# A change to a kernel

A Trainium2 kernel in Tile for eight cores. Each change is traced through the code before it is run; then its result is given, and at the end why.

## The inputs

From the reference program:

~~~python
kernel_name = 'mk_adj_resnorm_d2_adj_r2_b83687'
~~~

The reference program's inputs, by name, type and shape, before any split over the cores:

~~~text
x: bfloat16 [16, 512, 128]
adj: bfloat16 [16, 512, 512]
L0_gnn_w_se: bfloat16 [3, 128]
L0_gnn_b_se: bfloat16 [3]
L0_gnn_conv1_w: bfloat16 [128, 128, 1]
L0_gnn_bn1_g: bfloat16 [128]
L0_gnn_bn1_b: bfloat16 [128]
L0_gnn_bn1_m: bfloat16 [128]
L0_gnn_bn1_v: bfloat16 [128]
L0_gnn_conv2_w: bfloat16 [128, 128, 17]
L0_gnn_bn2_g: bfloat16 [128]
L0_gnn_bn2_b: bfloat16 [128]
L0_gnn_bn2_m: bfloat16 [128]
L0_gnn_bn2_v: bfloat16 [128]
L0_gnn_w_msg: bfloat16 [128, 128]
L0_gnn_b_msg: bfloat16 [128]
L0_gnn_w_ih: bfloat16 [384, 256]
L0_gnn_b_ih: bfloat16 [384]
L0_gnn_w_hh: bfloat16 [384, 128]
L0_gnn_b_hh: bfloat16 [384]
L1_gnn_W: bfloat16 [128, 128]
L1_gnn_bW: bfloat16 [128]
L1_gnn_wai: bfloat16 [1, 128]
L1_gnn_bai: bfloat16 [1]
L1_gnn_waj: bfloat16 [1, 128]
L1_gnn_baj: bfloat16 [1]
~~~

## The kernel

This version passes the check below. Parts that the changes do not touch are left out, as marked.

~~~python
import concourse.tile as tile
from concourse import bass, mybir
from concourse.libnrt import ArmIdentity, fabric_of
AF = mybir.ActivationFunctionType
OP = mybir.AluOpType
ET = mybir.EngineType
BF = mybir.dt.bfloat16
I16 = mybir.dt.int16
F32 = mybir.dt.float32
F32R = mybir.dt.float32r
ALL = ("core_a", "core_b", "hbm")
NB, N, D, TAPS, PAD = 2, 512, 128, 17, 8
MASK_NEG, SINK_NEG = -9000000000000000.0, -1000000000.0
def input_shard_spec():
    return {"x": (ALL, None, None), "adj": (ALL, None, None)}
class Bank:
    def __init__(self, shape, dt, name):
        self.shape, self.dt, self.name = shape, dt, name
        self.users, self.ap, self.spare = 0, None, 0
class Step:
    def __init__(self, ways, reads, writes, bias, lag):
        self.tilt, self.hold, self.pick = 0, 0, -1
        self.ways, self.reads, self.writes, self.bias, self.lag = ways, reads, writes, bias, lag
        self.eng, self.cost, self.fn = ways[0]
        self.deps, self.succ = {}, []
        self.banks = [k for k in reads if isinstance(k, Bank)]
class Plan:
    LAT = {("PE", "PE"): 0, ("V", "V"): 127, ("A", "A"): 142, ("G", "G"): 98, ("G", "V"): 80, ("V", "G"): 190, ("V", "A"): 128,
           ("A", "V"): 152, ("A", "G"): 70, ("V", "PE"): 150, ("A", "PE"): 155}
    def __init__(self):
        self.steps, self.seen_w, self.seen_r, self.bias = [], {}, {}, 0
    def add(self, ways, reads=(), writes=(), lag=0):
        s = Step(ways, list(reads), list(writes), self.bias, lag)
        for k in s.reads:
            for w in self.seen_w.get(k, ()):
                s.deps[w] = True
        for k in s.writes:
            for r in self.seen_r.get(k, ()):
                s.deps[r] = True
            if isinstance(k, Bank):
                for w in self.seen_w.get(k, ()):
                    s.deps[w] = True
        for k in s.reads:
            self.seen_r.setdefault(k, []).append(s)
        for k in s.writes:
            if isinstance(k, Bank):
                self.seen_w[k] = [s]
                self.seen_r[k] = []
            else:
                self.seen_w.setdefault(k, []).append(s)
        for k in set(s.reads + s.writes):
            if isinstance(k, Bank):
                k.users += 1
        s.deps.pop(s, None)
        self.steps.append(s)
        return s
    def lat(self, a, b):
        return a.lag + self.LAT.get((a, b), 200 if a == "PE" else 170 if b == "PE" else 140)
    def order(self, arrivals, engine_free):
        steps = self.steps
        for s in steps:
            s.succ = []
        for s in steps:
            for d in s.deps:
                d.succ.append(s)
        for s in reversed(steps):
            s.rank = s.cost + max([s.lag + self.LAT.get((s.eng, t.eng), 150) + t.rank for t in s.succ], default=0)
        for s in steps:
            s.prio = s.rank + s.bias + s.tilt
            s.at = {}
            s.base = max([arrivals[k] for k in s.reads if k in arrivals], default=0)
            s.left = len(s.deps)
        left = {}
        for s in steps:
            for k in set(s.reads + s.writes):
                if isinstance(k, Bank):
                    left[k] = left.get(k, 0) + 1
        free_at, banks, where, ticks, reader = dict(engine_free), [0] * 8, {}, {}, {}
        todo = [s for s in steps if not s.left]
        out, end_all = [], 0
        while todo:
            best = None
            for s in todo:
                need = [k for k in s.writes if isinstance(k, Bank) and k not in where]
                t0 = 0
                if need:
                    ok = [b for b in banks if b is not None]
                    if len(ok) <= max(k.spare for k in need):
                        continue
                    t0 = min(ok)
                way = None
                for w in s.ways if s.pick < 0 else s.ways[s.pick:s.pick + 1]:
                    t = max(t0, s.base, s.at.get(w[0], 0), free_at[w[0]])
                    for k in s.banks:
                        if k in reader and reader[k][0] != w[0]:
                            t = max(t, reader[k][1] + 140)
                    if way is None or t + w[1] < way[0] + way[1][1]:
                        way = (t, w)
                key = (way[0] + s.hold, -s.prio)
                if best is None or key < best[0]:
                    best = (key, s, need, way)
            assert best, "no bank can be freed"
            _, s, need, (t, w) = best
            got = []
            for k in need:
                i = min((b, i) for i, b in enumerate(banks) if b is not None)[1]
                banks[i] = None
                where[k] = i
                got.append((k, i))
            cost = w[1]
            if w[0] == "PE":
                tick = int((t + 1906) // 3413)
                cost *= 1.0 if ticks.get(tick - 1, 0) > 1570 else 1.62
                ticks[tick] = ticks.get(tick, 0) + w[1]
            end = t + cost
            free_at[w[0]] = end
            for k in s.banks:
                if k not in reader or reader[k][1] < end:
                    reader[k] = (w[0], end)
            end_all = max(end_all, end)
            out.append((s, w, t, got))
            todo.remove(s)
            for u in s.succ:
                for x in u.ways:
                    u.at[x[0]] = max(u.at.get(x[0], 0), end + s.lag + self.LAT.get((w[0], x[0]), 200 if w[0] == "PE" else 170 if x[0] == "PE" else 140))
                u.left -= 1
                if not u.left:
                    todo.append(u)
            for k in set(s.reads + s.writes):
                if isinstance(k, Bank):
                    left[k] -= 1
                    if not left[k]:
                        banks[where[k]] = end + 190
        assert len(out) == len(steps), "unplaced steps"
        return end_all, out
    def emit(self, order, alloc):
        for s, w, t, got in order:
            for k, i in got:
                k.ap = alloc(k, i)
            w[2]()
GH = "nmpT{}"
YH = "n{}"
GATE = (0, 0)
ONE_S = (1, 1)
ADD_M = (1, 1)
HALF = (1, 1)
ON_PE = (0, 1)
BIAS_Z = (0, 1)
SPLIT_Y = (0, 0)
TILT = []
HOLD = []
PICK = []
GATHERS = [[(0, 4)], [(0, 2), (2, 4)]]
def kernel(tc, ins, outs):
    nc = tc.nc
    V, S, T, G = nc.vector, nc.scalar, nc.tensor, nc.gpsimd
    out = outs[0]
    PIECES = 3
    with tc.sbuf_pool(name="const", bufs=1) as cp, tc.psum_pool(name="banks", bufs=1) as pp:
        def const(shape, dt, name):
            return cp.tile(shape, dt, name=name)
        land = const([128, 8, NB, 512], BF, "land")
        with tc.collective(replica_groups=[list(range(8))], shared_outs=[land[:]], sems=PIECES) as cc, \
                tc.manual_schedule():
            body(tc, nc, V, S, T, G, ins, out, const, pp, land, cc)
def body(tc, nc, V, S, T, G, ins, out, const, pp, land, cc):
    idle = const([128, 512], BF, "idle")
    V.memset(idle[:], 0.0)
    ident = const([128, 128], BF, "ident")
    ones = const([128, 128], BF, "ones")
    V.memset(ones[:], 1.0)
    G.affine_select(out=ident[:], in_=ones[:], compare_op=OP.is_equal, fill=0.0, base=0,
                    pattern=[[-1, 128]], channel_multiplier=1)
    xN = const([128, NB, 4, D], BF, "xN")
    wse = const([3, D], BF, "wse")
    vB = const([4, D], BF, "vB")
    vD = const([4, D], BF, "vD")
    vC = const([9, D], BF, "vC")
    c1N = const([128, D], BF, "c1N")
    c2N = const([128, D * TAPS], BF, "c2N")
    adjN = const([128, NB, 4, N], BF, "adjN")
    wihN = const([128, 3, 2 * D], BF, "wihN")
    whhN = const([128, 3, D], BF, "whhN")
    wmN = const([128, D], BF, "wmN")
    WN = const([128, D], BF, "WN")
    bmrow = const([128, D], BF, "bmrow")
    bab = const([128, 2], BF, "bab")
    V.memset(bmrow[:], 0.0)
    V.memset(bab[:], 0.0)
    ld = nc.sync.dma_start
    bnv = ["bn1_v", "bn2_v", "bn1_g", "bn2_g", "bn1_m", "bn2_m", "bn1_b", "bn2_b"]
    def tokens(src):
        return src.rearrange("(h p k) d -> p h k d", h=2, k=2)
    def tiles(dst):
        return dst.rearrange("p (h k) d -> p h k d", h=2)
    def row(q, t, i, name):
        q(out=t[i:i + 1, :], in_=ins["L0_gnn_" + name][None, :])
    ld(out=tiles(xN[:, 0]), in_=tokens(ins["x"][0]))
    ld(out=wse[:], in_=ins["L0_gnn_w_se"][:, :])
    ld(out=tiles(xN[:, 1]), in_=tokens(ins["x"][1]))
    ld(out=tiles(adjN[:, 0]), in_=tokens(ins["adj"][0]))
    for i in range(3):
        row(ld, vB, i, bnv[i])
    row(G.dma_start, vB, 3, bnv[3])
    ld(out=c1N[:], in_=ins["L0_gnn_conv1_w"].rearrange("o i k -> o (i k)"))
    ld(out=c2N[:], in_=ins["L0_gnn_conv2_w"].rearrange("o i k -> o (i k)"))
    ld(out=wmN[:], in_=ins["L0_gnn_w_msg"][:, :])
    ld(out=bmrow[0:1], in_=ins["L0_gnn_b_msg"][None, :])
    ld(out=wihN[:], in_=ins["L0_gnn_w_ih"].rearrange("(g p) i -> p g i", p=128))
    ld(out=whhN[:], in_=ins["L0_gnn_w_hh"].rearrange("(g p) i -> p g i", p=128))
    ld(out=tiles(adjN[:, 1]), in_=tokens(ins["adj"][1]))
    ld(out=WN[:], in_=ins["L1_gnn_W"][:, :])
    for i in range(4):
        row(G.dma_start, vD, i, bnv[4 + i])
    nhalf = const([128, 4], F32, "nhalf")
    V.memset(nhalf[:], -0.5)
    warm = const([128, 4], F32, "warm")
    S.activation(warm[:], nhalf[:], AF.Exp)
    share = const([128, 128], BF, "share")
    V.memset(share[:], 1.0 / 128)
    root = const([128, 2], BF, "root")
    V.memset(root[0:64], 0.07177734375 / 64)
    V.memset(root[64:128], ((4e-5 * D) ** 0.5 - 0.07177734375) / 64)
    Wrep = const([128, 96], BF, "Wrep")
    V.memset(Wrep[:], 0.0)
    hpad = const([128, NB, 2, 266], BF, "hpad")
    V.memset(hpad[:, :, :, 0:4], 0.0)
    V.memset(hpad[:, :, :, 260:], 0.0)
    zS = [const([128, 4, 129], BF, f"zS{b}") for b in range(NB)]
    wide = [const([128, 4, N + 1], F32, f"wd{b}") for b in range(NB)]
    R = [const([96, 512], F32R, f"R{b}") for b in range(NB)]
    L = [const([96, 512], F32R, f"L{b}") for b in range(NB)]
    for b in range(NB):
        V.memset(zS[b][:, :, 128:129], 1.0)
        V.memset(wide[b][:, :, 512:513], -SINK_NEG)
        if not b:
            V.memset(R[b][32:64].bitcast(F32), -1.0)
            V.memset(L[b][0:32].bitcast(F32), -1.0)
    cen = const([128, 128], BF, "cen")
    cenm = const([128, 128], BF, "cenm")
    plan = Plan()
    def dcost(n, x=1.0):
        return 65 + n / 0.96 / x
    def acost(n, aps=0, sb=0):
        return (93 if sb else 51) + 0.833 * n + 93 * aps
    def dve(n, fn, r, w, x=1.0):
        plan.add([("V", dcost(n, x), fn)], r, w)
    def act(n, fn, r, w, aps=0, sb=0):
        plan.add([("A", acost(n, aps, sb), fn)], r, w)
    def pool(cost, fn, r, w, lag=0):
        plan.add([("G", cost, fn)], r, w, lag)
    def pe(n, fn, r, w):
        plan.add([("PE", 0.514 * n, fn)], r, w)
    def evac(n, dst, src, r, w, x=1.0):
        plan.add([("V", dcost(n, x), lambda: V.tensor_copy(dst, src())), ("A", acost(n), lambda: S.copy(dst, src()))], r, w)
    def either(n, fn, r, w, x=1.0):
        plan.add([("V", dcost(n, x), lambda: fn(V)), ("G", (2.2 if x > 1 else 2.4) * n + 30, lambda: fn(G))], r, w)
    def mm(bank, sub, lhsT, rhs, start, stop, n, r):
        pe(n, lambda: T.matmul(sub(bank.ap), lhsT=lhsT, rhs=rhs, start=start, stop=stop, skip_group_check=True),
           r, [bank])
    def load_vc():
        for k, (dst, src) in enumerate(((vC[0:3, :], ins["L0_gnn_b_ih"].rearrange("(g p) -> g p", p=128)),
                                        (vC[3:6, :], ins["L0_gnn_b_hh"].rearrange("(g p) -> g p", p=128)),
                                        (vC[6:7, :], ins["L1_gnn_wai"][:, :]), (vC[7:8, :], ins["L1_gnn_waj"][:, :]),
                                        (vC[8:9, :], ins["L1_gnn_bW"][None, :]), (bab[0:1, 0:1], ins["L1_gnn_bai"][None, :]),
                                        (bab[0:1, 1:2], ins["L1_gnn_baj"][None, :]))):
            pool(500, lambda dst=dst, src=src: G.dma_start(out=dst, in_=src), [], ["vC" if k < 5 else "bab"], 2000)
    def stay_warm():
        for k in range(4):
            p = Bank([128, 512], F32, f"warm{k}")
            p.spare = 2
            mm(p, whole, idle[:, 0:128], idle[:], True, True, 512, ["warm"])
    def warm_up():
        p = Bank([128, 512], F32, "warmps")
        for k in range(4):
            mm(p, whole, idle[:, 0:128], idle[:], True, True, 512, [])
    whole = lambda ap: ap[:]
    xT = [const([128, 512], BF, f"xT{b}") for b in range(NB)]
    msg = [const([128, 4, 128], BF, f"msg{b}") for b in range(NB)]
    wmT = const([128, 128], BF, "wmT")
    def tposes(bank, srcs, r, n=128, k=128):
        def go():
            for i, s in enumerate(srcs):
                T.transpose(bank.ap[:, i] if len(srcs) > 1 else bank.ap[:], s, ident[0:k, 0:k])
        pe(n * len(srcs), go, r, [bank])
    def x_front(b):
        p = Bank([128, 4, 128], BF, f"xTp{b}")
        tposes(p, [xN[:, b, j] for j in range(4)], [f"x{b}"])
        evac(512, xT[b][:], lambda: p.ap[:].rearrange("p j q -> p (j q)"), [p], [f"xT{b}"], 2)
    def wse_prep():
        p = Bank([128, 3], BF, "wsep")
        tposes(p, [wse[:]], ["wse"], 3, 3)
        dve(9, lambda: V.tensor_copy(Wrep[:].rearrange("c (k w) -> c k w", w=32)[:, :, 0:3],
                                     p.ap[:].unsqueeze(1).broadcast_to([128, 3, 3])), [p], ["Wrep"])
    def sim(b):
        p2 = Bank([96, 512], F32, f"SS{b}")
        if ONE_S[b]:
            p = p2
        else:
            p = Bank([64, 512], F32, f"S{b}")
            mm(p, whole, Wrep[:, 0:64], xT[b][:], True, True, 512, ["Wrep", f"xT{b}"])
        mm(p2, whole, Wrep[:], xT[b][:], True, True, 512, ["Wrep", f"xT{b}"])
        h = 0.5 ** 0.5
        act(512, lambda: S.activation(R[b][0:32], p.ap[0:32], AF.Square, scale=h), [p], [f"RL{b}"])
        act(512, lambda: S.activation(L[b][32:64], p.ap[32:64], AF.Square, scale=h), [p], [f"RL{b}"])
        evac(512, R[b][64:96], lambda: p2.ap[64:96], [p2], [f"RL{b}"])
        evac(512, L[b][64:96], lambda: p2.ap[64:96], [p2], [f"RL{b}"])
    def wm_prep():
        p = Bank([128, 128], BF, "wmp")
        tposes(p, [wmN[:]], ["wm"])
        evac(128, wmT[:], lambda: p.ap[:], [p], ["wmT"], 2)
    bmb = const([128, 128], BF, "bmb")
    def bm_prep():
        p = Bank([128, 128], F32, "bmp")
        mm(p, whole, ones[:], bmrow[:], True, True, 128, ["bm"])
        evac(128, bmb[:], lambda: p.ap[:], [p], ["bmb"])
    def message(b):
        p = Bank([128, 4, 128], F32, f"msgp{b}")
        def go():
            if not ADD_M[b]:
                T.matmul(p.ap[:], lhsT=ones[:], rhs=bmrow[:].unsqueeze(1).broadcast_to([128, 4, 128]),
                         start=True, stop=False, skip_group_check=True)
            for j in range(4):
                T.matmul(p.ap[:, j], lhsT=xT[b][:, 128 * j:128 * j + 128], rhs=wmT[:], start=(ADD_M[b] and j == 0),
                         stop=(j == 3), skip_group_check=True)
# ... lines 326 to 343 left out
                def go(i=i, pa=pa, h=h):
                    for j in range(4):
                        T.transpose(pa.ap[:, i, j], adjN[:, b, j].rearrange("p (h q k) -> p h k q", h=2, k=2)[:, h, i],
                                    ident[:])
# ... lines 348 to 390 left out
            def go(p=pw, k0=k0, kn=kn):
                for k in range(kn):
                    T.matmul(p.ap[:, k], lhsT=c2v[:, k0 + k], rhs=dg2[:], start=(k == 0), stop=True,
                             skip_group_check=True)
# ... lines 395 to 400 left out
    PARTS = [[(0, 256), (256, 512)] if HALF[b] else [(0, 512)] for b in range(NB)]
    def conv(b):
# ... lines 403 to 417 left out
        ue, to = [const([128, 256], F32, f"{nm}{b}") for nm in ("ue", "to")]
# ... lines 419 to 426 left out
        either(256, lambda o: o.tensor_tensor(hp(ve[:]), xk[:, 0], hp(ue[:]), OP.add), [f"ue{b}", f"xT{b}"], [f"ve{b}"])
        every = [f"xcT{b}{t}" for t in range(len(PARTS[b]))]
        plan.add([("V", dcost(256, 4) + 63, lambda: V.tensor_scalar(ck[:, 0], hp(ve[:]), bi[:, 1:2], 0.0, OP.add, OP.max)),
                  ("A", acost(256, 1, 1), lambda: S.activation(ck[:, 0], hp(ve[:]), AF.Relu, bias=bi[:, 1:2]))],
                 [f"ve{b}", "bi"], every)
        for t, (lo, hi) in enumerate(PARTS[b]):
            conv_part(b, t, lo // 2, hi // 2, mix, t2, vo, ck)
    def conv_part(b, t, lo, hi, mix, t2, vo, ck):
        n = hi - lo
        q = Bank([128, n], F32, f"cs{b}{t}")
        for a in range(9):
            lhsT, key = (wsum[:, a], "wsum") if a < 8 else (w2T[:, 16], "w2T4")
            mm(q, whole, lhsT, mix[:, a + lo:a + hi], a == 0, a == 8, n, [key, f"mix{b}"])
        dve(n + 64, lambda: V.scalar_tensor_tensor(vo[:, lo:hi], q.ap[:], bi[:, 1:2], t2[:, lo:hi], OP.add, OP.add),
            [q, "bi", f"t2{b}"], [f"vo{b}{t}"])
        dst = ck[:, 1, lo // 128:hi // 128]
        src = vo[:, lo:hi].rearrange("d (h p) -> d h p", p=128)
        plan.add([("V", dcost(n, 4), lambda: V.tensor_scalar(dst, src, 0.0, None, OP.max)),
                  ("A", acost(n, 0, 1), lambda: S.activation(dst, src, AF.Relu))], [f"vo{b}{t}"], [f"xcT{b}{t}"])
    wihT = const([128, 2, 3, 128], BF, "wihT")
    whhT = const([128, 3, 128], BF, "whhT")
    WT = const([128, 128], BF, "WT")
# ... lines 449 to 491 left out
        def go():
            T.matmul(p3.ap[:, 0:128], lhsT=bWrep[:], rhs=cen[:], start=True, stop=True, skip_group_check=True)
            T.matmul(p3.ap[:, 128:130], lhsT=bWrep[:], rhs=cb[:, 6:8], start=False, stop=False, skip_group_check=True)
            T.matmul(p3.ap[:, 128:130], lhsT=ones[:], rhs=bab[:], start=False, stop=True, skip_group_check=True)
# ... lines 496 to 502 left out
    SQ = float(D) ** 0.5
    def gru(b):
        tiles_ = [const([128, 512], BF, f"{nm}{b}") for nm in ("tr", "tz", "q", "zm", "w", "n", "e", "wq", "x3")]
        x3 = tiles_[-1]
        plan.add([("V", dcost(512, 4), lambda: V.tensor_scalar(x3[:], xT[b][:], 3.0, None, OP.mult)),
                  ("G", 1452, lambda: G.tensor_scalar(x3[:], xT[b][:], 3.0, None, OP.mult))], [f"xT{b}"], [f"x3{b}"])
        for t, (lo, hi) in enumerate(PARTS[b]):
            gru_part(b, t, lo, hi, *tiles_)
    def gru_part(b, u, lo, hi, tr, tz, q, zm, w, n, e, w0, x3):
        c, N_, B = slice(lo, hi), hi - lo, f"{b}{u}"
        for dst, name, g in ((tr, "r", 0), (tz, "z", 1)):
            p = Bank([128, N_], F32, f"{name}{B}")
# ... lines 515 to 529 left out
            def wpool():
                G.tensor_tensor(w0[:, c], tz[:, c], xT[b][:, c], OP.mult)
                G.tensor_tensor(w[:, c], w0[:, c], x3[:, c], OP.add)
# ... lines 533 to 548 left out
        for h in range(lo // 256, hi // 256):
            K = f"{b}{h}"
            py = Bank([128, 2, 129], F32, f"y{K}")
            for k, (src, key, wt) in enumerate(terms):
                def go(src=src, wt=wt, k=k, py=py, h=h):
                    for i in range(2):
                        c0 = 256 * h + 128 * i
                        T.matmul(py.ap[:, i, 0:128], lhsT=src[:, c0:c0 + 128], rhs=wt[:], start=(i == 0 and k == 0),
                                 stop=(k == len(terms) - 1), skip_group_check=True)
                    if not k:
                        T.matmul(py.ap[:, :, 128], lhsT=ones[:], rhs=root[:], start=False, stop=True,
                                 skip_group_check=True)
                pe(256 if k else 300, go, [key, "cen", "cenm", YH.format(B)] if k < len(terms) - 1 else [key], [py])
            ss, r = [const([128, 2], F32, f"{nm}{K}") for nm in ("ss", "rb")]
            for i in range(2):
                junk = const([128, 129], BF, f"junk{K}{i}")
                act(129, lambda i=i, junk=junk, ss=ss, py=py: S.activation(junk[:], py.ap[:, i], AF.Square, scale=1 / SQ,
                                                                          accum_out=ss[:, i:i + 1]), [py], [f"ss{K}"], 1)
            pool(664, lambda r=r, ss=ss: G.tensor_tensor(r[:], ss[:], nhalf[:, 0:2], OP.pow), [f"ss{K}"], [f"rb{K}"])
            def onact(h=h, r=r, py=py):
                for i in range(2):
                    S.activation(x1[b][:, 2 * h + i], py.ap[:, i, 0:128], AF.Copy, scale=r[:, i:i + 1])
            plan.add([("V", dcost(256), lambda h=h, r=r, py=py: V.tensor_tensor(
                          x1[b][:, 2 * h:2 * h + 2], py.ap[:, :, 0:128], r[:].unsqueeze(2).broadcast_to([128, 2, 128]), OP.mult)),
                      ("A", 2 * acost(128, 1), onact)], [py, f"rb{K}"], [f"x1{K}"])
            pt = Bank([128, 2, 128], BF, f"x1Tp{K}")
            tposes(pt, [x1[b][:, 2 * h + i] for i in range(2)], [f"x1{K}"])
            evac(256, x1T[b][:, 256 * h:256 * h + 256], lambda pt=pt: pt.ap[:].rearrange("p a b -> p (a b)"), [pt],
                 [f"x1T{b}{h}"], 2)
    negm = [const([128, 4, N], BF, f"negm{b}") for b in range(NB)]
    yo = [land[:, 0, b].rearrange("p (j d) -> p j d", j=4) for b in range(NB)]
    def mask(b):
        for j in range(4):
            plan.add([("G", 1880, lambda j=j: G.tensor_scalar(negm[b][:, j], adjN[:, b, j], 0.0, MASK_NEG, OP.is_le, OP.mult)),
                      ("V", dcost(512, 4), lambda j=j: V.tensor_scalar(negm[b][:, j], adjN[:, b, j], 0.0, MASK_NEG,
                                                                       OP.is_le, OP.mult))], [f"adj{b}"], [f"ng{b}{j}"])
    def attn(b):
        vjx, vix, cx, kj, ki, kc = vj8, vi8, C8, "vj8", "vi8", "C8"
        X1T = [f"x1T{b}0", f"x1T{b}1"]
        def natural(sub, lhsT, r, start, stop):
            for h in range(2):
                mm(sub, lambda ap, h=h: ap[:, 256 * h:256 * h + 256], lhsT,
                   x1T[b][:, 256 * h:256 * h + 256].rearrange("d (k p) -> d p k", k=2), start and not h, stop, 256,
                   r + ([f"x1T{b}{h}"] if start else X1T))
        ajb = Bank([128, 512], F32, f"ajb{b}")
        natural(ajb, vjx[:], [kj], True, True)
        ajS = const([128, 512], BF, f"ajS{b}")
        evac(512, ajS[:], lambda: ajb.ap[:], [ajb], [f"ajS{b}"])
        ajL = const([128, 512], BF, f"ajL{b}")
        if not ON_PE[b]:
            plan.add([("V", dcost(512, 4), lambda: V.tensor_scalar(ajL[:], ajS[:], 0.25, None, OP.mult)),
                      ("A", acost(512, 0, 1), lambda: S.activation(ajL[:], ajS[:], AF.Copy, scale=0.25)),
                      ("G", 1452, lambda: G.tensor_scalar(ajL[:], ajS[:], 0.25, None, OP.mult))], [f"ajS{b}"], [f"ajL{b}"])
        pai = Bank([128, 4], F32, f"ai{b}")
        def go():
            for j in range(4):
                T.matmul(pai.ap[:, j:j + 1], lhsT=x1T[b][:, 128 * j:128 * j + 128], rhs=vix[:], start=(j == 0),
                         stop=(j == 3), skip_group_check=True)
        pe(200, go, [ki] + X1T, [pai])
        ai = const([128, 4], F32, f"aiS{b}")
        dve(66, lambda: V.tensor_scalar(ai[:], pai.ap[:], cx[:], None, OP.add), [pai, kc], [f"ai{b}"])
        for h in range(2):
            pz = Bank([128, 2, 128], F32, f"zz{b}{h}")
            def goz(pz=pz, h=h):
                for j in range(2):
                    c0 = 256 * h + 128 * j
                    T.matmul(pz.ap[:, j], lhsT=x1T[b][:, c0:c0 + 128], rhs=WT[:], start=(j == 0),
                             stop=(j == 1), skip_group_check=True)
                if BIAS_Z[b]:
                    T.matmul(pz.ap[:], lhsT=share[:], rhs=bWb[:].unsqueeze(1).broadcast_to([128, 2, 128]), start=False,
                             stop=True, skip_group_check=True)
            pe(512 if BIAS_Z[b] else 256, goz, ["WT", f"x1T{b}{h}"] + ["bWb"] * BIAS_Z[b], [pz])
            zd = zS[b][:, 2 * h:2 * h + 2, 0:128]
            if BIAS_Z[b]:
                evac(256, zd, lambda pz=pz: pz.ap[:], [pz], [f"zS{b}"])
            else:
                dve(256, lambda pz=pz, zd=zd: V.tensor_tensor(zd, pz.ap[:], bWb[:].unsqueeze(1).broadcast_to([128, 2, 128]), OP.add),
                    [pz, "bWb"], [f"zS{b}"])
        for h in range(2):
            K = f"{b}{h}"
            mx, den, ss, rb = [const([128, 2], F32, f"{nm}{K}") for nm in ("mx", "den", "ssb", "rrb")]
            ws, sk = wide[b][:, 2 * h:2 * h + 2], const([128, 2, 514], BF, f"pr{K}")
            for i in range(2):
                j = 2 * h + i
                rl = const([128, 512], BF, f"rl{K}{i}")
                plan.add([("V", dcost(512, 4) + 63, lambda rl=rl, j=j: V.tensor_scalar(rl[:], ajS[:], ai[:, j:j + 1], 0.0, OP.add, OP.max)),
                          ("A", acost(512, 1, 1), lambda rl=rl, j=j: S.activation(rl[:], ajS[:], AF.Relu, bias=ai[:, j:j + 1])),
                          ("G", 1961, lambda rl=rl, j=j: G.tensor_scalar(rl[:], ajS[:], ai[:, j:j + 1], 0.0, OP.add, OP.max))],
                         [f"ajS{b}", f"ai{b}"], [f"rl{K}{i}"])
                if ON_PE[b]:
                    pm = Bank([128, 512], F32, f"pm{K}{i}")
                    pm.spare = 1
                    mm(pm, whole, ident[:], negm[b][:, j], True, False, 512, [f"ng{b}{j}"] + X1T)
                    natural(pm, vj2[:], ["vj2"], False, True)
                    key, low = pm, lambda pm=pm: pm.ap[:]
                else:
                    nm = const([128, 512], BF, f"nm{K}{i}")
                    either(512, lambda o, nm=nm, j=j: o.tensor_tensor(nm[:], negm[b][:, j], ajL[:], OP.add),
                           [f"ng{b}{j}", f"ajL{b}"], [f"nm{K}{i}"], 2)
                    key, low = f"nm{K}{i}", lambda nm=nm: nm[:]
                dve(524, lambda i=i, ws=ws, mx=mx, rl=rl, low=low: V.tensor_tensor_reduce(
                    ws[:, i, 0:512], rl[:], low(), scale=-1.0, scalar=-SINK_NEG, op0=OP.add, op1=OP.min,
                    accum_out=mx[:, i:i + 1]), [f"rl{K}{i}", key], [f"mx{K}{i}", f"w{K}{i}"])
                act(512, lambda i=i, ws=ws, mx=mx, sk=sk: S.activation(sk[:, i, 0:513], ws[:, i], AF.Exp, scale=-1.0,
                                                                           bias=mx[:, i:i + 1]),
                    [f"w{K}{i}", f"mx{K}{i}"], [f"pr{K}{i}"], 1, 1)
            po = Bank([128, 2, 129], F32, f"po{K}")
            pt = Bank([128, 2, 4, 128], BF, f"pt{K}")
            y = const([128, 2, 129], F32, f"y2{K}")
            for i in range(2):
                def gop(pr=sk[:, i, 0:512], pt=pt, i=i):
                    for jm in range(4):
                        T.transpose(pt.ap[:, i, jm], pr.rearrange("p (h q k) -> p h k q", h=2, k=2)[:, jm // 2, jm % 2], ident[:])
                pe(512, gop, [f"pr{K}{i}"], [pt])
                pT = const([128, 4, 128], BF, f"pT{K}{i}")
                evac(512, pT[:], lambda pt=pt, i=i: pt.ap[:, i], [pt], [f"pT{K}{i}"], 2)
                def gov(pT=pT, po=po, i=i):
                    for jm in range(4):
                        T.matmul(po.ap[:, i], lhsT=pT[:, jm], rhs=zS[b][:, jm], start=(i == 0 and jm == 0),
                                 stop=(jm == 3), skip_group_check=True)
                pe(516, gov, [f"pT{K}{i}", f"zS{b}"], [po])
            dve(8, lambda den=den, po=po, sk=sk: V.tensor_tensor(den[:], po.ap[:, :, 128], sk[:, :, 512], OP.add),
                [po, f"pr{K}0", f"pr{K}1"], [f"den{K}"])
            dve(8, lambda den=den, y=y: V.tensor_scalar(y[:, :, 128], den[:], (1e-5 * D) ** 0.5, None, OP.mult),
                [f"den{K}"], [f"dd{K}"])
            if SPLIT_Y[b]:
                dx = const([128, 2, 128], F32, f"dx{K}")
                either(256, lambda o, dx=dx, den=den, h=h: o.tensor_tensor(
                    dx[:], x1[b][:, 2 * h:2 * h + 2], den[:].unsqueeze(2).broadcast_to([128, 2, 128]), OP.mult),
                    [f"den{K}", f"x1{K}"], [f"dx{K}"])
                dve(256, lambda y=y, dx=dx, po=po: V.tensor_tensor(y[:, :, 0:128], po.ap[:, :, 0:128], dx[:], OP.add),
                    [po, f"dx{K}"], [f"y2{K}0", f"y2{K}1"])
            for i in range(2):
                j = 2 * h + i
                if not SPLIT_Y[b]:
                    dve(190, lambda y=y, i=i, j=j, po=po, den=den: V.scalar_tensor_tensor(
                        y[:, i, 0:128], x1[b][:, j], den[:, i:i + 1], po.ap[:, i, 0:128], OP.mult, OP.add),
                        [po, f"den{K}", f"x1{K}"], [f"y2{K}{i}"])
                junk = const([128, 129], F32, f"junkb{K}{i}")
                plan.add([("A", acost(129, 1, 1), lambda y=y, i=i, ss=ss, junk=junk: S.activation(
                               junk[:], y[:, i], AF.Square, scale=1 / SQ, accum_out=ss[:, i:i + 1])),
                          ("V", dcost(137), lambda y=y, i=i, ss=ss, junk=junk: V.tensor_tensor_reduce(
                               junk[:], y[:, i], y[:, i], scale=1.0 / D, scalar=0.0, op0=OP.mult, op1=OP.add,
                               accum_out=ss[:, i:i + 1]))], [f"y2{K}{i}", f"dd{K}"], [f"ss2{K}"])
            pool(664, lambda ss=ss, rb=rb: G.tensor_tensor(rb[:], ss[:], nhalf[:, 0:2], OP.pow), [f"ss2{K}"], [f"rrb{K}"])
            def yact(y=y, rb=rb, h=h):
                for i in range(2):
                    S.activation(yo[b][:, 2 * h + i], y[:, i, 0:128], AF.Copy, scale=rb[:, i:i + 1])
            plan.add([(e, c, lambda y=y, rb=rb, h=h, o=o: o.tensor_tensor(
                yo[b][:, 2 * h:2 * h + 2], y[:, :, 0:128], rb[:].unsqueeze(2).broadcast_to([128, 2, 128]), OP.mult))
                for e, c, o in (("V", 337, V), ("G", 570, G))] + [("A", 2 * acost(128, 1, 1), yact)],
                [f"rrb{K}", f"y2{K}0", f"y2{K}1"], [f"yo{K}"])
        for n, (lo, hi) in enumerate(GATHERS[b]):
            pool(400, lambda n=n, lo=lo, hi=hi: gather(b, lo, hi, n + sum(len(g) for g in GATHERS[:b])),
                 [f"yo{b}{h}" for h in range(2) if lo <= 2 * h < hi], [f"sent{b}{n}"], 2500)
            plan.add([("Q", 728 * (hi - lo), lambda: None)], [f"sent{b}{n}"], [f"stored{b}{n}"])
    def gather(b, lo, hi, piece):
        src = yo[b][:, lo:hi].rearrange("p j d -> p (j d)")
        lnd = land[:, :, b, D * lo:D * hi]
        dst = out.rearrange("(r b) (h p k) d -> b h p r (k d)", b=NB, h=2, k=2)[b]
        fab = fabric_of("TRN2")
        everyone = [ArmIdentity(k, n=128) for k in range(128)]
        by_logical = {a.logical: a for a in everyone}
        sem = cc.sems[piece]
        for arm in tc.SwitchCoreId(engines=[ET.Pool, ET.SP], n=128):
            rank = arm.logical % 8
            base = arm.logical - rank
            r0 = by_logical[base].pa
            mask = lambda a: fab.get_dma_mask(a.pa.rid, int(a.pa.se_id), r0.rid, int(r0.se_id))
            if rank:
                cc.remote_dma(lnd[:, rank], src, remote_sem=sem, pid=r0.pnc,
                              routing_id=r0.rid, dma_engine_mask=mask(arm))
            else:
                inc = sum(bin(mask(by_logical[base + r])).count("1") for r in range(1, 8))
                cc.wait_entry_barrier(synchronizes=[])
                cc.wait_inc(sem, inc, acquire=[lnd[:, 1:]])
                for h in range(lo // 2, hi // 2):
                    nc.sync.dma_start(out=dst[h], in_=land[:, :, b, 256 * h:256 * h + 256])
    warm_up()
    plan.bias = -20000
    plan.add([("V", 541, lambda: V.memset(R[1][32:64].bitcast(F32), -1.0)),
              ("G", 600, lambda: G.memset(R[1][32:64].bitcast(F32), -1.0))], [], ["RL1"])
    plan.add([("V", 541, lambda: V.memset(L[1][0:32].bitcast(F32), -1.0)),
              ("G", 600, lambda: G.memset(L[1][0:32].bitcast(F32), -1.0))], [], ["RL1"])
    for o, src, x, op, r, w in ((cen, ident, -1.0 / 128, OP.add, [], "cen"), (cenm, cen, -1.0, OP.mult, ["cen"], "cenm")):
        plan.add([("V", 103, lambda o=o, src=src, x=x, op=op: V.tensor_scalar(o[:], src[:], x, None, op)),
                  ("G", 420, lambda o=o, src=src, x=x, op=op: G.tensor_scalar(o[:], src[:], x, None, op))], r, [w])
    plan.bias = 30000
    for b in range(NB):
        x_front(b)
    wse_prep()
    wm_prep()
    if any(ADD_M):
        bm_prep()
    conv_prep()
    load_vc()
    gate_prep()
    attn_prep()
    for b in range(NB):
        plan.bias = 30000 * (1 - b)
        sim(b)
        message(b)
        nmp(b)
        conv(b)
        gru(b)
        plan.bias = 0 * (1 - b)
        mask(b)
        attn(b)
    plan.bias = -90000
    stay_warm()
    arrivals = dict(x0=2400, wse=2400, x1=3150, adj0=4750, vB=4780, c1=4980, c2=6750, wm=6950, bm=6950, wih=7550, whh=8100, adj1=9650, W=9850, warm=2400, vD=6800, vC=9900)
    engine_free = dict(V=2050, A=1500, G=4150, PE=550, Q=0)
    for s, t, h, k in zip(plan.steps, TILT, HOLD, PICK):
        s.tilt, s.hold, s.pick = t, h, k
    plan.arrv, plan.efv = arrivals, engine_free
    best = plan.order(arrivals, engine_free)
    plan.emit(best[1], lambda k, i: pp.tile(k.shape, k.dt, name=k.name, tag=f"bank{i}"))
    return best
~~~

## The check

Each version is built for the chip and then run in the instruction-level simulator with its race detector on. The run must end, and the outputs must be finite and agree with the reference within bounds. A version can fail by a data race, a semaphore race, a deadlock, NaN or inf, wrong values, a read of memory that it has not written, or a refusal by the build. The simulator fills memory that was never written with NaN and refuses most reads of bytes that still belong to an earlier tile. Tile gives a tile its slot at its first write; tiles of one tag take their slots in the order in which the code first writes them, while other ready work may be reordered; a deadlock over slots is found when the kernel is built.

## Change 1, to the kernel above

~~~diff
--- before.py
+++ after.py
@@ -147,20 +147,20 @@
 ON_PE = (0, 1)
 BIAS_Z = (0, 1)
 SPLIT_Y = (0, 0)
-TILT = []
-HOLD = []
-PICK = []
-GATHERS = [[(0, 4)], [(0, 2), (2, 4)]]
+TILT = [238251, 238579, 767972, 661070, 694934, 553851, 612187, 608256, 193334, 557079, 190911, 224678, 88343, 557315, 703310, 217568, 693206, 635018, 846810, 575004, 556629, 634520, 680816, 580270, 705788, 571911, 579500, 746376, 676322, 551605, 694467, 216830, 688925, 558888, 690686, 200571, 696912, 230332, 691797, 146487, 683791, 488872, 734687, 736636, 660981, 636988, 642881, 495502, 693794, 178717, 694596, 87169, 41002, 690964, 476520, 690127, 251251, 217652, 514125, 483839, 460871, 580867, 79450, 735684, 203327, 264469, 253815, 81115, 756018, 655943, 205543, 213202, 495093, 868693, 222599, 344470, 614635, 206153, 695008, 577040, 69717, 722822, 704397, 702143, 73139, 698415, 679674, 684537, 222219, 581178, 824383, 685071, 864542, 695547, 219984, 56885, 681448, 692701, 238896, 85982, 635703, 586513, 702955, 65038, 729345, 692215, 681114, 687151, 688764, 691635, 683424, 845562, 675293, 689544, 696040, 688220, 686516, 851032, 693290, 692540, 683521, 846266, 69795, 257051, 195732, 487961, 635885, 532780, 684161, 677537, 842967, 647030, 677541, 649443, 677891, 689617, 636249, 573274, 478303, 681927, 249302, 681921, 680856, 647317, 649525, 852811, 650698, 640245, 95138, 194097, 554649, 690340, 650403, 170930, 640785, 735082, 638266, 634577, 641869, 651017, 259233, 561693, 586190, 633883, 658052, 691871, 165476, 648049, 186372, 175681, 607240, 731242, 638746, 104396, 548446, 73208, 72440, 690969, 651839, 626487, 659368, 247957, 731546, 168400, 717960, 728602, 578516, 579632, 190554, 168311, 850567, 168651, 629242, 725389, 580396, 753028, 640028, 644604, 644662, 103770, 62610, 199369, 645732, 584281, 86818, 778480, 249709, 194843, 473299, 90939, 97799, 51727, 229578, 156059, 736920, 644241, 104195, 263239, 597032, 107732, 235216, 697468, 599696, 734642, 250799, 400842, 494124, 76682, 489686, 750025, 195783, 465679, 154141, 463449, 78593, 152743, 78464, 540845, 107037, 98199, 98177, 74684, 249755, 73375, 354210, 73795, 698447, 160766, 79772, 484724, 217481, 744896, 402962, 214457, 492948, 112425, 501529, 444592, 240522, 541029, 107030, 103447, 390211, 0, 0, 736320, 690191, 264870, 611134, 243113, 556624, 224948, 226097, 486381, 97631, 192055, 674418, 625750, 107564, 759654, 283705, 91133, 225570, 714316, 720044, 718106, 731452, 293591, 623933, 190330, 662958, 221791, 481278, 689861, 874648, 130260, 518755, 719102, 874185, 777787, 719399, 666440, 761185, 758765, 142884, 639609, 489633, 487070, 317474, 212065, 827264, 316810, 50681, 98868, 90490, 360913, 233849, 476818, 137574, 91258, 645285, 51867, 825441, 641906, 218603, 668382, 202531, 51419, 319733, 92922, 69412, 477178, 625594, 358357, 37227, 61134, 121630, 625954, 456459, 213797, 69108, 69577, 596342, 122299, 397390, 720236, 692254, 215347, 175646, 389074, 692995, 358192, 192480, 60055, 586351, 335725, 622289, 624675, 205919, 693538, 96005, 837698, 67907, 243848, 262194, 819618, 236237, 255134, 252513, 154175, 461579, 732884, 692177, 366259, 218037, 362416, 693260, 786600, 775418, 777936, 591378, 733835, 622429, 99097, 644115, 229829, 198452, 135187, 477856, 697615, 238764, 819761, 148944, 211996, 196616, 78059, 616919, 136180, 603138, 538953, 783212, 475263, 862853, 730242, 666746, 246306, 417294, 71686, 482635, 764397, 759400, 463415, 621674, 69827, 88971, 203974, 863104, 697460, 621056, 460298, 546635, 251115, 124100, 570644, 478561, 156658, 202511, 717318, 718444, 66827, 76183, 700998, 542515, 701491, 96512, 470783, 193620, 74862, 463469, 244113, 69587, 720084, 646307, 860379, 621000, 249554, 420926, 485764, 162563, 216289, 625650, 125882, 626632, 106093, 103537, 73820, 626050, 196825, 542524, 543227, 84731, 388863, 543740, 391720, 636762, 614379, 448931, 784556]
+HOLD = [0, 199, -37, 0, -339, 610, 0, -22, -340, 552, 0, 93, 6, -374, 0, 172, 0, 0, 274, -327, 0, -243, 44, -358, 0, 0, -207, 84, 0, 4, 0, -346, -8, 0, 30, -343, 79, 427, 142, 87, -87, 254, 327, 413, 352, 0, 0, 0, -60, 0, 149, 0, 0, 173, 46, -6, 0, 0, -350, -84, 0, 511, -1500, -1500, -20, 96, -185, 461, 22, 0, 194, -93, 0, 0, -51, 0, 455, -52, 71, -40, 0, 562, 273, -11, 325, 371, 327, 0, 0, 0, 42, 78, 521, 77, 402, 0, -176, 160, -349, 95, 104, 409, 401, -1500, 504, 29, 687, 84, 0, 0, 142, 0, -71, 164, 0, 0, 0, -355, -29, 100, 0, -150, -292, 0, 0, 211, 0, 0, -246, -250, -453, -97, -51, 0, 98, -43, 0, 0, 0, -820, -323, -457, 91, -239, 0, 71, 0, -323, 0, -57, -57, -1500, -178, 0, 815, -1452, -889, -588, 0, -1500, 0, 193, 0, -1401, -266, -422, -257, 0, -366, 269, 53, 0, 0, -190, 0, -18, 502, -1500, -430, -250, 187, -1500, -89, -158, 355, -1500, 288, -300, -77, -1500, -327, -54, -548, 81, 0, 0, 53, -446, -227, 0, -109, -3, 223, 0, 467, 186, 0, -305, 0, 1267, -19, 235, 1120, -175, 337, 0, 354, 1212, 399, 185, -257, 64, -284, 0, -36, 366, 207, 0, 0, 484, 356, 152, -379, 75, 989, -189, 107, 380, -240, 0, 0, -43, 582, 192, 70, -282, 253, -225, -135, 372, 299, 417, 0, 0, 216, 0, 324, 103, 390, -47, 0, 0, 0, 0, 0, 0, 287, 0, 0, 57, 360, -237, 0, 381, -2, -248, 269, 1125, 201, -331, 562, 1168, 0, 13, 186, -1158, -281, -126, 351, -175, 0, 0, -242, 1133, 385, 432, 65, 209, -311, 0, -232, 74, 369, -102, 357, 304, 377, 253, 0, 0, -34, 243, 0, -475, -243, 0, 0, -250, 0, 864, 462, -164, 0, 380, 15, 0, -68, 0, -286, 1369, 1011, 558, 330, -273, 0, -133, 0, 171, 0, -161, 0, -112, 422, -259, 0, -262, 213, 0, 0, 0, -273, -373, 0, 0, 171, 0, 526, 353, 204, -57, 133, 427, 0, -118, -514, 357, 0, -310, 281, 0, -176, -224, -223, 200, -241, 0, -79, -12, -23, 334, 0, 475, 0, 0, -140, -715, 0, 38, 59, -97, 437, -832, 0, 0, 0, 0, 0, -30, 7, 168, -71, 113, -4, -34, 536, 711, 583, -990, 59, 279, 216, 2, 534, 350, 0, 0, 330, 571, 592, 552, 490, 0, 0, 0, 140, 0, 135, -62, 0, 594, 202, 59, 0, -295, 0, 0, -393, -289, -77, 1070, 1467, 193, 0, 0, -387, 475, 297, 454, 448, 514, 156, 0, 0, -431, -288, 85, -656, -289, 598, 228, 0, 435, 97, 0, 244, 805, 582, 596]
+PICK = [-1, -1, -1, -1, 1, 1, -1, 0, -1, -1, -1, 1, -1, -1, -1, 1, -1, 0, -1, -1, -1, -1, -1, -1, -1, -1, -1, -1, -1, 0, -1, 1, -1, 0, -1, 1, -1, 0, -1, 1, -1, -1, -1, -1, -1, -1, -1, -1, -1, 0, -1, -1, -1, -1, 1, -1, -1, -1, -1, -1, -1, -1, 0, -1, -1, 0, -1, -1, -1, 1, -1, -1, -1, -1, -1, -1, -1, 1, -1, -1, 1, -1, -1, -1, -1, -1, -1, -1, -1, -1, -1, -1, -1, -1, -1, -1, -1, -1, -1, -1, -1, 1, -1, -1, 1, -1, -1, -1, -1, -1, -1, -1, -1, -1, -1, -1, -1, -1, -1, -1, -1, -1, -1, -1, -1, 1, -1, -1, -1, -1, -1, -1, -1, -1, -1, -1, -1, -1, -1, -1, -1, -1, -1, -1, -1, -1, -1, -1, -1, 0, 0, -1, -1, -1, -1, -1, -1, -1, -1, -1, -1, -1, -1, -1, -1, -1, -1, -1, 0, -1, -1, -1, -1, -1, 0, -1, 1, -1, -1, -1, -1, -1, -1, -1, -1, -1, -1, 0, 0, -1, -1, -1, -1, -1, -1, -1, -1, -1, -1, -1, 0, -1, -1, -1, 1, 0, 1, -1, -1, -1, 0, -1, -1, -1, -1, -1, -1, -1, 1, -1, -1, 1, 1, -1, -1, -1, 0, -1, -1, 1, -1, -1, -1, -1, -1, -1, 0, -1, 1, -1, 0, -1, -1, 0, -1, -1, -1, -1, -1, -1, -1, 0, -1, -1, -1, -1, -1, -1, 0, -1, 1, -1, -1, -1, -1, -1, -1, -1, -1, -1, -1, -1, 1, -1, -1, -1, -1, -1, -1, -1, -1, -1, -1, -1, -1, -1, -1, -1, -1, -1, -1, -1, -1, 1, -1, -1, 1, -1, -1, -1, -1, -1, -1, -1, -1, -1, -1, -1, -1, -1, -1, -1, -1, -1, 1, -1, -1, 1, 1, 0, -1, -1, -1, -1, -1, -1, -1, -1, -1, -1, -1, -1, -1, -1, -1, -1, -1, -1, -1, -1, -1, 0, -1, -1, -1, -1, -1, -1, -1, -1, -1, -1, -1, 0, 1, -1, -1, -1, -1, -1, -1, -1, -1, -1, -1, -1, 1, -1, 1, -1, -1, -1, -1, -1, -1, -1, -1, -1, -1, -1, 1, -1, -1, -1, -1, -1, -1, -1, -1, -1, -1, -1, 0, -1, -1, 1, -1, 0, -1, -1, -1, 1, -1, -1, -1, -1, -1, 1, 0, -1, -1, -1, -1, -1, 2, -1, -1, -1, -1, -1, -1, 0, -1, -1, -1, -1, -1, -1, -1, 1, -1, 1, -1, -1, -1, -1, -1, -1, -1, -1, -1, -1, -1, -1, -1, -1, -1, 0, -1, -1, -1, -1, -1, -1, -1, 0, -1, 1, -1, 1, -1, -1, -1, -1, -1, -1, -1, -1]
+GATHERS = [[(0, 2), (2, 4)], [(0, 2), (2, 4)]]
 def kernel(tc, ins, outs):
     nc = tc.nc
     V, S, T, G = nc.vector, nc.scalar, nc.tensor, nc.gpsimd
     out = outs[0]
-    PIECES = 3
+    PIECES = 4
     with tc.sbuf_pool(name="const", bufs=1) as cp, tc.psum_pool(name="banks", bufs=1) as pp:
         def const(shape, dt, name):
             return cp.tile(shape, dt, name=name)
         land = const([128, 8, NB, 512], BF, "land")
-        with tc.collective(replica_groups=[list(range(8))], shared_outs=[land[:]], sems=PIECES) as cc, \
+        with tc.collective(replica_groups=[list(range(8))], shared_outs=[land[:]], sems=2 * PIECES) as cc, \
                 tc.manual_schedule():
             body(tc, nc, V, S, T, G, ins, out, const, pp, land, cc)
 def body(tc, nc, V, S, T, G, ins, out, const, pp, land, cc):
@@ -700,8 +700,9 @@
                 [f"rrb{K}", f"y2{K}0", f"y2{K}1"], [f"yo{K}"])
         for n, (lo, hi) in enumerate(GATHERS[b]):
             pool(400, lambda n=n, lo=lo, hi=hi: gather(b, lo, hi, n + sum(len(g) for g in GATHERS[:b])),
-                 [f"yo{b}{h}" for h in range(2) if lo <= 2 * h < hi], [f"sent{b}{n}"], 2500)
+                 [f"yo{b}{h}" for h in range(2) if lo <= 2 * h < hi], [f"sent{b}{n}"], 2600)
             plan.add([("Q", 728 * (hi - lo), lambda: None)], [f"sent{b}{n}"], [f"stored{b}{n}"])
+    sent = {}
     def gather(b, lo, hi, piece):
         src = yo[b][:, lo:hi].rearrange("p j d -> p (j d)")
         lnd = land[:, :, b, D * lo:D * hi]
@@ -716,8 +717,12 @@
             r0 = by_logical[base].pa
             mask = lambda a: fab.get_dma_mask(a.pa.rid, int(a.pa.se_id), r0.rid, int(r0.se_id))
             if rank:
-                cc.remote_dma(lnd[:, rank], src, remote_sem=sem, pid=r0.pnc,
+                cc.remote_dma(lnd[:, rank], src, remote_sem=sem, local_sem=cc.sems[4 + piece], pid=r0.pnc,
                               routing_id=r0.rid, dma_engine_mask=mask(arm))
+                sent.setdefault(arm.logical, []).append((cc.sems[4 + piece], bin(mask(arm)).count("1"), src))
+                if len(sent[arm.logical]) == 4:
+                    for done, n, read in sent[arm.logical]:
+                        cc.wait_inc(done, n, acquire_for_writing=[read], block_collective=True)
             else:
                 inc = sum(bin(mask(by_logical[base + r])).count("1") for r in range(1, 8))
                 cc.wait_entry_barrier(synchronizes=[])
~~~

### Trace

1. The diff hunk by hunk.
   - `TILT`, `HOLD` and `PICK` go from empty to full lists, so steps get priorities, start penalties and forced ways.
   - `GATHERS[0]` becomes `[(0, 2), (2, 4)]`. This touches `land[:, :, 0, ...]`, the step list and the piece numbers.
   - `PIECES` goes from 3 to 4, and `sems=2 * PIECES` gives 8 collective semaphores.
   - The gather's lag goes from 2500 to 2600.
   - `sent = {}` is new.
   - On non-root ranks `remote_dma` gains `local_sem=cc.sems[4 + piece]`. At the fourth gather a loop waits on four local semaphores with `acquire_for_writing=[read]` and `block_collective=True`.

2. Can the lists make an illegal order? `HOLD` enters only `key = (way[0] + s.hold, -s.prio)`, and `TILT` enters only `s.prio`. A step enters `todo` only when `u.left` is zero, so no value lets a step precede one in its `deps`. A hold of -1500 makes a step chosen early, yet `t` is still the maximum of its real bounds. Since `t` only models time and Tile derives the real waits from emission order, dependencies survive any value.

3. Do the keys force every needed order, now that the order moves?
   - For a `Bank`, `add` makes each write depend on the previous writer and on its readers. `pm` therefore runs its `start=True` identity matmul first, then the two `natural` matmuls with start False, then the reader.
   - `po` has i = 0 (start at jm = 0) before i = 1. The Trainium skill says `first_mm` clears the bits of the whole bank on the written quadrants. The chain forbids a reversed pair.
   - `py` is chained in the same way, and the `root` columns come after the k = 0 clear.
   - The `R[1]` and `L[1]` memsets write key `RL1`, which the sim steps also write at other partitions. Their order does not matter, and readers of `RL1` depend on all of its writers.
   - `wide`'s column 512 and `zS`'s column 128 are set before the plan starts.
   - `den` reads `sk[:, :, 512]` after both `pr` keys.
   - Left out in part are attn_prep, conv, conv_prep, gate_prep, gru_part, message and nmp, whose keys cannot be checked here.

4. Can `PICK` name a way that a step lacks? Then `s.ways[s.pick:s.pick + 1]` is empty, `way` stays None and the build stops. Counting from the front:
   - Steps 0–3 are warm-up matmuls, with -1 each.
   - Steps 4 and 5 are the two memsets with V and G ways, with 1 and 1.
   - Step 6, `cen`, has -1; step 7, `cenm`, has 0.
   - Step 8 is a transpose (-1), 9 an evac (-1), 10 a transpose (-1), 11 an evac (1).
   - Steps 12, 13 and 14 have one way each (-1). Step 15 is the wm evac (1), 16 a matmul (-1), 17 the bm evac (0).

   All of these are legal.

5. Counting `PICK` from the back, b = 1:
   - The last eight entries are -1: four `stay_warm` matmuls and gather, Q, gather, Q.
   - Before them comes 1 on `yo` (three ways, so G, on SBUF operands `y` and `rb`), then -1 on the pow.
   - Then come 1 on the second `ss`, -1 on its y2 step and 0 on the first `ss`.
   - Seven -1 follow: y2, dd, den, gov1, evac1, gop1 and gov0. The 0 before them is evac0.
   - Fifteen -1 follow: gop0, then two passes of exp, reduce, three matmuls and `rl`, which is 13 steps, then `yo` and pow of h = 0.
   - Then 1, -1, 1 on the two `ss` steps, seven -1 and a 0 on evac0.
   - Six -1 follow, and then the single 2 falls on `rl` of i = 1, which has V, A and G ways.

   The lists line up at both ends with two extra steps for b = 0. Only a middle stretch passes through unseen steps.

6. Does any forced way read PSUM on Pool? The Trainium skill says GpSimd cannot touch PSUM. The printed G ways are `rl` (ajS, ai), x3, ajL, `mask`, `yo`, and the `either` steps on SBUF tiles. Every `evac` offers only V and A. A pick of 1 on an evac is ACT, which may read PSUM and write SBUF.

7. Can bank placement deadlock? `where` assigns a bank only when one is not None, and a bank returns at `banks[where[k]] = end + 190`, once its last user has been placed. Emission follows that order, so a tag's next tile is first written after every user of the earlier tile in the code. A schedule without a free bank would trip `assert best`. That cannot be simulated without the hidden steps. No printed line shows it, and `spare` keeps the optional banks back.

8. The split gather for b = 0.
   - Piece (0, 2): the key filter `lo <= 2 * h < hi` gives h = 0, so it reads `yo00`. `src` is columns 0–255 and `lnd` is `land[:, :, 0, 0:256]`.
   - Piece (2, 4): h = 1, key `yo01`, columns 256–511.
   - On the root, h runs over `range(0, 1)` and then `range(1, 2)`, so both halves of `dst` are stored once. The DMA reads all eight ranks of those columns: ranks 1–7 acquired by `lnd[:, 1:]`, and rank 0 from local `yo`.
   - The widths match: 256 bf16 on each side.

9. Semaphore indices. Piece is `n + sum(len(g) for g in GATHERS[:b])`: 0 and 1 for b = 0, 2 and 3 for b = 1. Remote semaphores are 0..3 and local ones 4..7, and eight exist. Could one wait be met by another's increments? Each index serves one piece and one purpose. A root's 4..7 are neither incremented nor waited on. Root waits stay per piece, at seven senders' popcounts.

10. The local wait's count: is it the right total? The entry stored is `bin(mask(arm)).count("1")`. It is the same per-sender popcount that the root sums for the remote side of the same transfer. The Trainium skill says each participating engine posts +1 when its work is done, and that only the full count means everything has landed. Popcount agrees with one increment per engine on the local side. How `local_sem` is raised beyond that is not printed. If it added more, an exact-increment wait could be left ambiguous; this stays a residual risk.

11. Can the new wait hang? All four waits sit after the fourth `remote_dma` in one arm, whichever gather is emitted fourth, because `sent` counts emissions per `arm.logical`. Each waited transfer was issued earlier in the same arm's stream. No root line waits on a sender's local semaphore. Hence there is no cycle. Later Pool work on a sender would merely be delayed.

12. Names and regions. `sent` is a closure dict defined before the plan is emitted. The loop's `n` and `read` are local to `gather`, which takes no `n`. `acquire_for_writing` covers the sender's own `land[:, 0, b]` slices, and no printed step writes `yo` after its gather. All four sources were complete before they were sent, through the `yo` keys. Remote writes go to ranks 1–7 of the root's `land`, so they do not meet the sources.

13. Weighing. No printed line gives a fault. The riskiest new access is the wait on `cc.sems[4 + piece]` with the popcount; it closes on `local_sem=cc.sems[4 + piece]`, which uses one semaphore per piece, beside the matching `inc` sum. Smaller risks are an unseen key exposed by the new order and the count behind `local_sem`. The forecast is that the version should pass; the likeliest failure otherwise would concern semaphores.

Verdict before the run: it passes the check (chance of passing: 77 in 100).

### Result

The version passed the check.

## Why change 1 passed

A near version failed with a semaphore race:

~~~text
concourse.bass_interp.WorkerRaceCondition: Worker process crashed during simulation: 2 (exit code 1), 7 (exit code 1)
Worker 2 raised bass_rust.SemaphoreRace: Pool (I-4423) clears semaphore 105:collective_4_88 from 16 to 0 but is not ordered after these increments of it, which may then land after it:
Pool (I-1208) (incremented it to 16)
(The other workers' errors are in this exception's `raised`, and on stderr.)
~~~

From that version to this one:

~~~diff
--- before.py
+++ after.py
@@ -720,7 +720,7 @@
                 cc.remote_dma(lnd[:, rank], src, remote_sem=sem, local_sem=cc.sems[4 + piece], pid=r0.pnc,
                               routing_id=r0.rid, dma_engine_mask=mask(arm))
-                sent.setdefault(rank, []).append((cc.sems[4 + piece], bin(mask(arm)).count("1"), src))
-                if len(sent[rank]) == 4:
-                    for done, n, read in sent[rank]:
+                sent.setdefault(arm.logical, []).append((cc.sems[4 + piece], bin(mask(arm)).count("1"), src))
+                if len(sent[arm.logical]) == 4:
+                    for done, n, read in sent[arm.logical]:
                         cc.wait_inc(done, n, acquire_for_writing=[read], block_collective=True)
             else:
~~~

The place that could most easily have broken is the Python-side bookkeeping of the sends. `SwitchCoreId(..., n=128)` yields 128 arms, and `rank = arm.logical % 8` gives sixteen arms the same rank.

Here `sent.setdefault(arm.logical, [])` gives each arm its own list. It gains one entry per gather and reaches 4 at the fourth, so each sender's arm holds four waits, one per slot from `cc.sems[4 + piece]`. With `block_collective=True` they run as Pool waits, so the increments are ordered before Pool's later clear.

The near version keyed the list by `rank`. Within the first gather the fourth arm sharing a rank brought `len(sent[rank])` to 4. Only that arm got waits, all four on that first gather's slot. The length then passed 4, and no later arm or gather matched `== 4`. The other senders raised their local slots with no wait.

That is the message: Pool (I-4423) clears `collective_4_88` from 16 to 0, not ordered after Pool (I-1208). I-1208 is likely the first piece's `remote_dma` and I-4423 likely the closing clear.

The deciding rule comes from the message: a clear must be ordered after every earlier increment of its semaphore. Here every count that `cc.wait_inc` announces is waited for at the end of the kernel; an increment of a collective semaphore that no `cc.wait_inc` announces has no such wait. The simulator pass settles nothing about the chip.

The trace in hindsight. Step 11 decided it: "`sent` counts emissions per `arm.logical`" places the four waits at each arm's fourth gather. It used this only against a hang; the clear after the increments, which the near version's message names, was never examined.

Step 6 is false in "The printed G ways are", offered as a full list: it omits `cen`, `cenm`, the two plan memsets and the `pool` steps, none of which reads PSUM. Step 9 is false in "A root's 4..7 are neither incremented nor waited on": arms may announce different totals on one slot, and the join pads the root's arm up to the senders' count, which is waited for at the end of the kernel.

Steps 3, 5 and 7 rested in part on left-out lines. The pass settles, for this run, step 10's doubt over the `local_sem` count and step 7's over bank placement.

To carry over. When sends inside `SwitchCoreId` arms gain a `local_sem`, check that the Python list deciding where waits are emitted is keyed per arm, and that every arm which sends emits a wait on each of its slots before the semaphores are cleared.
